# A change to a kernel

A Trainium2 kernel in raw Bass. Each change is traced through the code before it is run; then its result is given, and at the end why.

## The inputs

The reference program's inputs, by name, type and shape:

~~~text
L0_attn_x: float32 [16, 256, 128]
L0_attn_a_log: float32 [128, 16]
L0_attn_b: float32 [128, 16]
L0_attn_c: float32 [128, 16]
L0_attn_dt_w: float32 [128, 128]
L0_attn_dt_b: float32 [128]
L0_attn_conv_w: float32 [128, 1, 3]
L0_attn_conv_b: float32 [128]
L0_ffn_ln_g: float32 [128]
L0_ffn_ln_b: float32 [128]
L0_ffn_Wq: float32 [128, 1024]
L0_ffn_Wk: float32 [128, 1024]
L0_ffn_Wv: float32 [128, 1024]
L0_ffn_q_scale: float32 [16, 1, 64]
L0_ffn_k_scale: float32 [16, 1, 64]
L0_ffn_Wo: float32 [1024, 128]
L0_ffn_gate_w: float32 [128, 8]
L0_ffn_gate_b: float32 [8]
L0_ffn_w1: float32 [8, 128, 512]
L0_ffn_b1: float32 [8, 512]
L0_ffn_w2: float32 [8, 512, 128]
L0_ffn_b2: float32 [8, 128]
~~~

## The kernel

This version passes the check below. Parts that the changes do not touch are left out, as marked.

~~~python
from contextlib import ExitStack
import numpy as np
import concourse.bass as bass
from concourse import mybir
from concourse.alu_op_type import AluOpType as ALU
F32 = mybir.dt.float32
F16 = mybir.dt.float16
BF16 = mybir.dt.bfloat16
ACT = mybir.ActivationFunctionType
AX = mybir.AxisListType
NSEQ, SEQ, D = 16, 256, 128
P = 128
T = SEQ // P
H, DH = 16, 64
HD = H * DH
NE, FF = 8, 512
FC = FF // P
DS = 16
# ... lines 19 to 22 left out
NJ = 4 * T
NT = 5 * T
WS = 64.0
LN_EPS, L2_EPS = 1e-5, 1e-12
QK_SCALE = 10.0
DT_MIN, DT_MAX = 0.001, 0.1
# ... lines 29 to 31 left out
KN = 4
# ... lines 33 to 35 left out
def build(nc, x, a_log, b, c, dt_w, dt_b, conv_w, conv_b, ln_g, ln_b, Wq, Wk, Wv, q_scale, k_scale,
          Wo, gate_w, gate_b, w1, b1, w2, b2, out):
    ctx = ExitStack()
    with ctx:
# ... lines 40 to 48 left out
        wh = sb("wh", [P, 3 * HD], F16)
        wl = sb("wl", [P, 3 * HD], F16)
        w1h = sb("w1h", [P, NE * FF], F16)
        w1l = sb("w1l", [P, NE * FF], F16)
# ... lines 53 to 56 left out
        dtwT = sb("dtwT", [P, D])
        b1r = sb("b1r", [NE * FC, P])
        b1c = sb("b1c", [P, NE * FC])
        cols = sb("cols", [P, 8])
# ... lines 61 to 76 left out
        xin = sb("xin", [P, T, D])
        xn = sb("xn", [P, T, D])
        z = sb("z", [P, T, D])
# ... lines 80 to 91 left out
        raw = sb("raw", [P, NJ, 512])
        sq = sb("sq", [P, 2, 512])
        ssq = sb("ssq", [P, NJ * 8])
        nve = sb("nve", [P, NJ * 8])
        nln = sb("nln", [P, NJ * 8])
        ny = sb("ny", [P, NJ * 8])
        nu = sb("nu", [P, NJ * 8])
        nw = sb("nw", [P, NJ * 8])
        nr = sb("nr", [P, NJ * 8])
        Qs = sb("Qs", [P, T, H // 2, 4, DH], F16)
        Kh = sb("Kh", [P, T, H, 2, DH], F16)
        Kl = sb("Kl", [P, T, HD], F16)
        QT = sb("QT", [P, H, SEQ], F16)
        KT = sb("KT", [P, H, SEQ], F16)
        KL = sb("KL", [P, H // 2, SEQ], F16)
        Vh = sb("Vh", [P, T, HD], F16)
        Vl = sb("Vl", [P, T, HD], F16)
# ... lines 109 to 115 left out
        On = sb("On", [P, 2, T, GH * DH])
        OT = sb("OT", [P, HD // P, SEQ])
# ... lines 118 to 125 left out
        z2 = sb("z2", [P, T, D])
# ... lines 127 to 136 left out
        hid = sb("hid", [P, 2, FC, SEQ])
        acc = sb("acc", [P, T, D])
        aexp = sb("aexp", [P, DS, SEQ])
# ... lines 140 to 153 left out
        er = sb("er", [P, T])
        e1 = sb("e1", [P, T, D])
        e2 = sb("e2", [P, T, D])
        xy = sb("xy", [P, T, D])
        fin = sb("fin", [P, T, D])
# ... lines 159 to 166 stand in the diff
        sum_b = bank[4:6]
        misc_b = bank[6:8]
        names = """d_small d_w d_w1 d_w2 d_wo d_rows x_loaded xres_loaded fin_free
            const_pool const_vec w_high w_low w1_high w1_low setup_tr setup_vec setup_act
            g_vec g_act g_tr
            qk_ready qk_raw qk_sq qk_sum qc_done q_norm q_hi q_lo n_vec n_act k_norm k_hi k_lo
# ... lines 173 to 179 left out
        S = {n: sem(n) for n in names}
        (d_small, d_w, d_w1, d_w2, d_wo, d_rows, x_loaded, xres_loaded, fin_free,
         const_pool, const_vec, w_high, w_low, w1_high, w1_low, setup_tr, setup_vec, setup_act,
         g_vec, g_act, g_tr,
         qk_ready, qk_raw, qk_sq, qk_sum, qc_done, q_norm, q_hi, q_lo, n_vec, n_act, k_norm, k_hi, k_lo,
# ... lines 185 to 199 left out
        def bodies(eng, prologue, body, tail):
            prologue()
            body(0, older=False, old=False, new=True, newer=True)
            body(1, older=False, old=True, new=True, newer=True)
            with eng.Fori(2, NSEQ - 2) as i:
                body(i, older=True, old=True, new=True, newer=True)
            body(NSEQ - 2, older=True, old=True, new=True, newer=False)
            body(LAST, older=True, old=True, new=False, newer=False)
            tail()
        def from_one(eng, semaphore, value):
            if not isinstance(value, int) or value > 0:
                eng.wait_ge(semaphore, value)
        def pt_copied(s, h):
            on_act = sum(n in PT_ACT for n in range(h + 1))
# ... lines 214 to 219 stand in the diff
            def load_x(s):
                if not isinstance(s, int) or s > 0:
                    sp.wait_ge(g_vec, (s - 1) * KG + 10)
                sp.dma_start(xin[:, :, :], tiles(x[s])).then_inc(x_loaded, 16)
            def load_xres(s):
                if not isinstance(s, int) or s > 0:
                    sp.wait_ge(xb_done, s)
                sp.dma_start(xres[:, :, :], tiles(x[s])).then_inc(xres_loaded, 16)
# ... lines 228 to 237 stand in the diff
                for n, src in enumerate((ln_g, ln_b, dt_b, conv_b)):
                    sp.dma_start(cols[:, n:n + 1], src.unsqueeze(1)).then_inc(d_small, 16)
                sp.dma_start(cols[:, 4:7], conv_w.rearrange("p a k -> p (a k)")).then_inc(d_small, 16)
                sp.dma_start(grow[:, :], ln_g.partition_broadcast(P)).then_inc(d_small, 16)
                sp.dma_start(brow[:, :], ln_b.partition_broadcast(P)).then_inc(d_small, 16)
                sp.dma_start(gbrow[:, :], gate_b.partition_broadcast(P)).then_inc(d_small, 16)
                sp.dma_start(crow[:, :], q_scale.rearrange("h a d -> (h a d)").partition_broadcast(P)
# ... lines 245 to 260 stand in the diff
                    store_out(i - 2)
            def tail():
                store_out(LAST - 1)
                store_out(LAST)
                sp.wait_ge(fin_free, 16 * (NSEQ + 1))
            bodies(sp, prologue, body, tail)
        @block.tensor
        def _(pe):
            mm, tr = nc.tensor.matmul, nc.tensor.transpose
            def turn(s):
                pe.wait_ge(g_vec, s * KG + 20)
                for t in range(T):
                    tr(misc_b[0][:, t * P:(t + 1) * P], xn[:, t, :], ident[:, :])
                for t in range(T):
                    last = tr(misc_b[0][:, SEQ + t * P:SEQ + (t + 1) * P], z[:, t, :], ident[:, :])
                last.then_inc(g_tr, 1)
            def split(dst, s, t, w0, ready):
                hi, lo = hTh[:, t * P:(t + 1) * P], hTl[:, t * P:(t + 1) * P]
                mm(dst, hi, wh[:, w0:w0 + 512], start=True, stop=False)
                mm(dst, lo, wh[:, w0:w0 + 512], start=False, stop=False)
                mm(dst, hi, wl[:, w0:w0 + 512], start=False, stop=True).then_inc(ready, 1)
            def project(s, j):
                if j == 0:
                    pe.wait_ge(g_vec, (s + 1) * KG)
                if j >= 2:
                    pe.wait_ge(qk_raw, s * NJ + j - 1)
                t, w = divmod(j, 4)
                split(misc_b[j % 2][:, :], s, t, w * 512, qk_ready)
            def project_v(s, j):
                if j == 0:
                    pe.wait_ge(qk_raw, (s + 1) * NJ)
                    from_one(pe, o_vec, (s - 1) * KO)
                if j >= 2:
                    pe.wait_ge(v_lo, s * 2 * T + j - 1)
                t, w = divmod(j, 2)
                split(misc_b[j % 2][:, :], s, t, 2 * HD + w * 512, v_ready)
            def turn_qk(s, n):
                if n < 4:
                    pe.wait_ge(k_hi, s * 2 * T + n + 1)
                elif n < 8:
                    pe.wait_ge(q_lo, s * 2 * T + n - 3)
                else:
                    pe.wait_ge(k_lo, s * 2 * T + 2 * (n - 7))
                if n >= 2:
                    pe.wait_ge(t_done, s * NT + n - 1)
                dst = turn_b[n % 2][:, :].bitcast(F16)
                for m in range(8):
                    if n < 8:
                        t, h = (n % 4) // 2, (n % 2) * 8 + m
                    if 4 <= n < 8:
                        src = Qs[:, t, h // 2, 2 * (h % 2):2 * (h % 2) + 2, :].rearrange("p a d -> p (a d)")
                    elif n < 4:
                        src = Kh[:, t, h, :, :].rearrange("p a d -> p (a d)")
                    else:
                        src = Kl[:, n - 8, m * P:(m + 1) * P]
                    last = tr(dst[:, m * P:(m + 1) * P], src, ident16[:, :])
                last.then_inc(t_ready, 1)
            def scores(s, h, before):
                if h == 0:
                    pe.wait_ge(t_done, (s + 1) * NT)
                if h < 2 and before:
                    pe.wait_ge(gelu_done, (s - 1) * NE * FC - 2 * (1 - h))
                if h >= 2:
                    pe.wait_ge(ex_done, s * 2 * H + 2 * (h - 1))
                o, p0 = score_b[h % 2], DH * (h % 2)
                for t in range(T):
# ... lines 327 to 330 left out
                    mm(dst, q[p0:p0 + DH, :], KL[p0:p0 + DH, h // 2, 0:keys], start=False, stop=False)
                    last = mm(dst[:, t * P:keys], identb[:, :], maskb[:, :], start=False, stop=True)
                last.then_inc(sc_ready, 1)
            def turn_p(s, h):
                pe.wait_ge(p_lo, s * H + h + 1)
                dst = turn_b[h % 2][:, :].bitcast(F16)
                for n, src in enumerate((Ph, Pl)):
# ... lines 338 to 341 left out
            def weigh(s, h, before):
# ... lines 343 to 353 left out
                for t in range(T):
                    dst = sum_b[g % 2][:, (t * GH + h % GH) * DH:(t * GH + h % GH + 1) * DH]
                    terms = [(a, kb) for kb in range(t + 1) for a in ((0, Vh), (0, Vl), (1, Vh))]
                    for n, ((half, v), kb) in enumerate(terms):
                        last = mm(dst, PT[:, h % 2, half, t + kb, :], v[:, kb, h * DH:(h + 1) * DH],
# ... lines 359 to 367 left out
            def output(s, part, before=True):
                o0, o1 = misc_b
                if part < T:
                    t = part
# ... lines 372 to 375 left out
                    for m in range(HD // P):
                        last = mm(sum_b[1][:, t * P:(t + 1) * P], OT[:, m, t * P:(t + 1) * P],
                                  wos[:, m, :], start=(m == 0), stop=(m == HD // P - 1))
                    if t == T - 1:
                        last.then_inc(wo_ready, 1)
                elif part == 2:
# ... lines 382 to 386 left out
                elif part == 3:
# ... lines 388 to 392 left out
                elif part == 4:
# ... lines 394 to 403 left out
            def expert_up(s, e):
                if e == 0:
                    pe.wait_ge(o_vec, s * KO + 13)
                for q in (2 * e, 2 * e + 1):
                    if q >= 2:
                        pe.wait_ge(gelu_done, s * NE * FC + 2 * (q - 1))
                    for m in range(2):
                        f = (2 * q + m) * P
                        dst = score_b[q % 2][:, m * SEQ:(m + 1) * SEQ]
                        mm(dst, w1h[:, f:f + P], h2h[:, :], start=True, stop=False)
                        mm(dst, w1h[:, f:f + P], h2l[:, :], start=False, stop=False)
                        last = mm(dst, w1l[:, f:f + P], h2h[:, :], start=False, stop=True)
                    last.then_inc(w1_ready, 1)
            def expert_down(s, e):
                pe.wait_ge(gelu_done, s * NE * FC + FC * (e + 1))
                if e >= 2:
                    pe.wait_ge(acc_done, s * NE * T + T * (e - 1))
                for t in range(T):
                    for m in range(FC):
                        last = mm(sum_b[e % 2][:, t * P:(t + 1) * P], hid[:, e % 2, m, t * P:(t + 1) * P],
                                  w2s[:, e * FC + m, :], start=(m == 0), stop=(m == FC - 1))
                    last.then_inc(w2_ready, 1)
            def step_sizes(s):
                pe.wait_ge(c_vec, s * KC + 3)
                pe.wait_ge(v_lo, (s + 1) * 2 * T)
                mm(misc_b[1][:, 0:SEQ], dtwT[:, :], xf[:, :], start=True, stop=True).then_inc(dt_ready, 1)
# ... lines 430 to 435 left out
            def heads(i, k, old, older):
                if 1 <= k < H:
                    scores(i, k, older)
                if 5 <= k < H + 5:
                    weigh(i, k - 5, older)
                if 3 <= k < H + 3:
                    turn_p(i, k - 3)
                if k in (10, 14, 18):
                    turn_o(i, (k - 10) // GH)
                if k == 21:
# ... lines 446 to 468 stand in the diff
                for k in range(H + 1):
                    heads(i, k, old, older)
                    if old and k in (1, 2):
                        output(i - 1, k - 1, older)
                    if old and k == 4:
                        turn_y(i - 1)
                    if old and k == 7:
                        output(i - 1, 2)
                    if new and 2 <= k < 2 + NJ:
# ... lines 478 to 480 left out
                    if old and k == 10:
                        if new:
                            pe.wait_ge(qk_raw, (i + 2) * NJ - 1)
                        output(i - 1, 3)
                    if old and k == 14:
                        if new:
                            pe.wait_ge(qk_raw, (i + 2) * NJ)
# ... lines 488 to 490 left out
                    if old and k == 15:
# ... lines 492 to 495 left out
                if old:
                    pe.wait_ge(ex_done, (i + 1) * 2 * H)
                for m in range(NE + 2):
                    for k in (H + 1 + 2 * m, H + 2 + 2 * m):
                        heads(i, k, old, older)
                        if old and k % 2 == 1 and m < NE:
# ... lines 502 to 507 stand in the diff
                        expert_down(i - 1, m - 1)
                    if new and m == 3:
                        project_v(i + 1, 2)
                        project_v(i + 1, 3)
                    if new and 2 <= m < 7:
                        turn_qk(i + 1, 2 * m - 4)
                        turn_qk(i + 1, 2 * m - 3)
                    if new and m == 6:
                        if newer:
                            pe.wait_ge(v_lo, (i + 2) * 2 * T)
                            turn(i + 2)
                        step_sizes(i + 1)
            def tail():
# ... lines 521 to 523 left out
                for part in range(2, 4):
                    output(LAST, part)
# ... lines 526 to 534 left out
        def _(act):
            fn = nc.scalar.activation
# ... lines 537 to 540 left out
            def inverse_root(semaphore, at, src, ln, dst, eps):
                fn(ln, src, ACT.Ln, bias=eps).then_inc(semaphore, 1)
                act.wait_ge(semaphore, at + 1)
                fn(dst, ln, ACT.Exp, scale=-0.5).then_inc(semaphore, 1)
            def norm(s, n):
                act.wait_ge(g_vec, s * KG + (4, 14)[n])
                inverse_root(g_act, s * KGA + 2 * n, gmv[:, :, 1], gln[:, :], gy[:, :], eps_ln[:, :])
            def copy_raw(s, j):
                act.wait_ge(qk_ready, s * NJ + j + 1)
                fn(raw[:, j, :], misc_b[j % 2][:, :], ACT.Copy).then_inc(qk_raw, 1)
            def norm_qk(s):
                act.wait_ge(qk_sum, (s + 1) * NJ)
                inverse_root(n_act, s * 2, ssq[:, :], nln[:, :], ny[:, :], eps_l2[:, :])
            def v_high(s, j):
                t, w = divmod(j, 2)
                act.wait_ge(v_ready, s * 2 * T + j + 1)
                if j == 0:
                    from_one(act, pv_done, s * H)
                fn(Vh[:, t, w * 512:(w + 1) * 512], misc_b[j % 2][:, :], ACT.Copy,
                   scale=1.0 / WS).then_inc(v_hi, 1)
            def copy_turned(s, n):
                act.wait_ge(t_ready, s * NT + n + 1)
                dst, src = turned(n)
                fn(dst, src, ACT.Copy).then_inc(t_done, 1)
            def k_high(s, n):
                t, w = divmod(n, 2)
                act.wait_ge(k_norm, s * 2 * T + n + 1)
# ... lines 568 to 573 stand in the diff
            def copy_output(s):
                act.wait_ge(wo_ready, s + 1)
                fn(z2[:, :, :].rearrange("p t d -> p (t d)"), sum_b[1][:, 0:SEQ], ACT.Copy).then_inc(wo_copied, 1)
            def gate_exps(s):
                act.wait_ge(o_vec, s * KO + 17)
                for t in range(T):
                    fn(ge[:, t, :], gl[:, t, :], ACT.Exp, accum_out=gs[:, t:t + 1]).then_inc(o_act, 1)
            def exps(s, h):
                act.wait_ge(mx_done, (s * H + h + 1) * T)
                if h < 3:
                    from_one(act, p_lo, s * H)
                else:
                    act.wait_ge(p_lo, s * H + h - 2)
                for t in range(T):
                    keys = (t + 1) * P
                    fn(P32[:, h % 3, t * P:t * P + keys], score_b[h % 2][:, t * P:t * P + keys], ACT.Exp,
                       bias=mx[:, h % 2, t:t + 1],
                       accum_out=rs[:, h // GH, t, h % GH:h % GH + 1]).then_inc(ex_done, 1)
            def copy_pt(s, h):
                act.wait_ge(pt_ready, s * H + h + 1)
                from_one(act, pv_done, s * H + h - 1)
                fn(PT[:, h % 2, :, :, :].rearrange("p a b q -> p (a b q)"),
                   turn_b[h % 2][:, :].bitcast(F16)[:, 0:6 * P], ACT.Copy).then_inc(pt_act, 1)
            def copy_ot(s, g):
                act.wait_ge(ot_ready, s * NG + g + 1)
                if g == 0:
                    from_one(act, wo_ready, s)
                fn(OT[:, 2 * g:2 * g + 2, :].rearrange("p m q -> p (m q)"), sum_b[g % 2][:, :],
                   ACT.Copy).then_inc(ot_done, 1)
            def decay(s, d):
                if d == 0:
                    act.wait_ge(c_vec, s * KC + 5)
                fn(aexp[:, d, :], dt[:, :], ACT.Exp, scale=negA[:, d:d + 1]).then_inc(a_done, 1)
            def step_tanh(s):
                act.wait_ge(dt_ready, s + 1)
                fn(th[:, :], misc_b[1][:, 0:SEQ], ACT.Tanh, bias=half_dtb[:, :], scale=0.5
                   ).then_inc(tanh_done, 1)
            def gelus(s, e):
                for q in (2 * e, 2 * e + 1):
# ... lines 613 to 615 left out
                    for m in range(2):
                        f = 2 * q + m
                        fn(hid[:, e % 2, f % FC, :], score_b[q % 2][:, m * SEQ:(m + 1) * SEQ],
                           ACT.Gelu_apprx_tanh, bias=b1c[:, f:f + 1], scale=1.0 / WS).then_inc(gelu_done, 1)
            def last_norm(s):
                act.wait_ge(e_vec, s * KE + 4)
                inverse_root(e_act, s * 2, emv[:, :, 1], eln[:, :], ey[:, :], eps_ln[:, :])
            def prologue():
                with_exp_and_ln()
# ... lines 625 to 653 stand in the diff
            def heads(i, k):
                if k - 4 in PT_ACT:
                    copy_pt(i, k - 4)
                if k in (11, 15, 19):
                    copy_ot(i, (k - 11) // GH)
                if k == 21:
                    copy_ot(i, NG - 1)
            def body(i, older, old, new, newer):
                for k in range(H + 1):
# ... lines 663 to 665 left out
                    if new and 3 <= k < 3 + NJ:
                        copy_raw(i + 1, k - 3)
                    heads(i, k)
                    if old and k == 3:
# ... lines 670 to 672 left out
                    if newer and k == 3:
                        norm(i + 2, 0)
                    if old and k == 4:
                        root_o(i - 1)
                    if newer and k == 10:
                        norm(i + 2, 1)
                    if old and k == 12:
                        gate_exps(i - 1)
                    if new and k == 12:
# ... lines 682 to 687 stand in the diff
                    if new and 1 <= m < 3:
                        k_high(i + 1, 2 * m - 2)
                        k_high(i + 1, 2 * m - 1)
                    if new and 3 <= m < 8:
                        copy_turned(i + 1, 2 * m - 6)
                        copy_turned(i + 1, 2 * m - 5)
                    for k in (H + 1 + 2 * m, H + 2 + 2 * m):
                        heads(i, k)
                    if old and m < NE:
# ... lines 697 to 707 left out
                    gelus(LAST, e)
                with_exp_and_ln()
                last_norm(LAST)
            bodies(act, prologue, body, tail)
# ... lines 712 to 721 stand in the diff
                nc.gpsimd.tensor_tensor(raw[:, 4 * t + w, :], raw[:, 4 * t + w, :],
                                        crow[:, w * 512:(w + 1) * 512], ALU.mult).then_inc(qc_done, 1)
            def q_low(s, n):
                t, w = divmod(n, 2)
                pool.wait_ge(q_hi, s * 2 * T + n + 1)
                pair = Qs[:, t, 4 * w:4 * w + 4, :, :]
# ... lines 728 to 753 stand in the diff
                                        ).then_inc(p_lo, 1)
            def x_bias(s):
                pool.wait_ge(xres_loaded, 16 * (s + 1))
                from_one(pool, xy_done, s)
                nc.gpsimd.tensor_tensor(xb[:, :, :], xres[:, :, :],
                                        brow[:, :].unsqueeze(1).broadcast_to([P, T, D]), ALU.add
                                        ).then_inc(xb_done, 1)
            def prologue():
# ... lines 762 to 765 left out
                                        base=0, pattern=[[-1, P]], channel_multiplier=1
                                        ).then_inc(const_pool, 1)
                nc.gpsimd.affine_select(out=mask[:, :], in_=mask[:, :], compare_op=ALU.is_ge, fill=MASKED,
                                        base=0, pattern=[[-1, P]], channel_multiplier=1
# ... lines 770 to 788 stand in the diff
                        x_bias(i - 1)
                    if new and 4 <= k < 4 + NJ:
                        square(i + 1, k - 4)
                    if 2 <= k:
                        p_low(i, k - 2)
                if new:
                    for n in range(2 * T):
                        k_unit(i + 1, n)
                    for n in range(2 * T):
                        q_scaled(i + 1, n)
# ... lines 799 to 802 left out
                    for n in range(2 * T):
                        k_low(i + 1, n)
# ... lines 805 to 808 left out
        def _(dve):
            V = nc.vector
            def root_step(n, semaphore, done, root_ready, ve, y0, a, b_, dst, src, eps):
                if n == 0:
                    dve.wait_ge(semaphore, done)
                    V.tensor_scalar(ve, src, eps, None, ALU.add).then_inc(semaphore, 1)
                    dve.wait_ge(*root_ready)
                    dve.wait_ge(semaphore, done + 1)
                    V.scalar_tensor_tensor(a, y0, -0.5, ve, ALU.mult, ALU.mult).then_inc(semaphore, 1)
                elif n == 1:
                    dve.wait_ge(semaphore, done + 2)
                    V.tensor_tensor(b_, a, y0, ALU.mult).then_inc(semaphore, 1)
                else:
                    dve.wait_ge(semaphore, done + 3)
                    V.scalar_tensor_tensor(dst, b_, 1.5, y0, ALU.add, ALU.mult).then_inc(semaphore, 1)
# ... lines 824 to 826 left out
            def aggregate(semaphore, done, st6, mv):
                dve.wait_ge(semaphore, done)
# ... lines 829 to 831 left out
            def normalise(semaphore, done, dst, src, mv, r):
                dve.wait_ge(semaphore, done)
                for t in range(T):
                    V.tensor_scalar(dst[:, t, :], src(t), mv[:, t, 0:1], r[:, t:t + 1],
                                    ALU.subtract, ALU.mult).then_inc(semaphore, 1)
            def g_step(s, n):
                at = s * KG
                if n < 12:
                    src = (lambda t: xin[:, t, :]) if n < 6 else (lambda t: xn[:, t, :])
                    at += 10 * (n // 6)
                if n in (0, 6):
                    if n == 0:
                        dve.wait_ge(x_loaded, 16 * (s + 1))
                    else:
                        dve.wait_ge(g_vec, at)
                    stats(g_vec, src, gst)
                elif n in (1, 7):
                    aggregate(g_vec, at + 2, gst, gmv)
                elif n in (2, 3, 4, 8, 9, 10):
                    root_step(n % 6 - 2, g_vec, at + 4, (g_act, s * KGA + 2 + 2 * (n // 6)), gve[:, :],
                              gy[:, :], gu[:, :], gw[:, :], gr[:, :], gmv[:, :, 1], LN_EPS)
                elif n in (5, 11):
                    normalise(g_vec, at + 8, (xn, z)[n // 6], src, gmv, gr)
                elif n == 12:
                    dve.wait_ge(g_tr, s + 1)
                    V.tensor_copy(xnT[:, 1:SEQ + 1], misc_b[0][:, 0:SEQ]).then_inc(g_vec, 1)
                    V.tensor_scalar(hT[:, :], misc_b[0][:, SEQ:2 * SEQ], lng, lnb, ALU.mult, ALU.add
                                    ).then_inc(g_vec, 1)
                elif n == 13:
                    dve.wait_ge(g_vec, at + 22)
                    V.tensor_copy(hTh[:, :], hT[:, :]).then_inc(g_vec, 1)
                else:
                    dve.wait_ge(g_vec, at + 23)
                    V.tensor_tensor(hTl[:, :], hT[:, :], hTh[:, :], ALU.subtract).then_inc(g_vec, 1)
            def qk_sums(s, j):
                dve.wait_ge(qk_sq, s * NJ + j + 1)
                V.tensor_reduce(ssq[:, j * 8:(j + 1) * 8], sq[:, j % 2, :].rearrange("p (h d) -> p h d", d=DH),
                                AX.X, ALU.add).then_inc(qk_sum, 1)
            def q_high(s, n):
                t, w = divmod(n, 2)
                dve.wait_ge(q_norm, s * 2 * T + n + 1)
                V.tensor_copy(Qs[:, t, 4 * w:4 * w + 4, 0:4:3, :],
                              raw[:, 4 * t + w, :].rearrange("p (a h d) -> p a h d", h=2, d=DH)).then_inc(q_hi, 1)
            def norm_step(s, n):
                if n == 0:
                    dve.wait_ge(qk_sum, (s + 1) * NJ)
                from_zero = s * KN
                if n == 0:
                    V.tensor_scalar(nve[:, :], ssq[:, :], L2_EPS * WS * WS, None, ALU.add).then_inc(n_vec, 1)
                    dve.wait_ge(n_act, s * 2 + 2)
                    dve.wait_ge(n_vec, from_zero + 1)
                    V.scalar_tensor_tensor(nu[:, :], ny[:, :], -0.5, nve[:, :], ALU.mult, ALU.mult
                                           ).then_inc(n_vec, 1)
                elif n == 1:
                    dve.wait_ge(n_vec, from_zero + 2)
                    V.tensor_tensor(nw[:, :], nu[:, :], ny[:, :], ALU.mult).then_inc(n_vec, 1)
                else:
                    dve.wait_ge(n_vec, from_zero + 3)
                    V.scalar_tensor_tensor(nr[:, :], nw[:, :], 1.5, ny[:, :], ALU.add, ALU.mult
                                           ).then_inc(n_vec, 1)
# ... lines 892 to 897 left out
            def maxima(s, h):
                dve.wait_ge(sc_ready, s * H + h + 1)
# ... lines 900 to 902 left out
            def p_high(s, h):
                dve.wait_ge(ex_done, s * 2 * H + 2 * h + 2)
                from_one(dve, pt_ready, s * H + h - 1)
                V.tensor_copy(Ph[:, h % 2, :], P32[:, h % 3, :]).then_inc(p_hi, 1)
            def copy_pt(s, h):
                dve.wait_ge(pt_ready, s * H + h + 1)
# ... lines 909 to 911 left out
            def inverse_sums(s, g):
                dve.wait_ge(ex_done, s * 2 * H + 2 * GH * (g + 1))
                V.reciprocal(rr[:, g % 2, :], rs[:, g, :, :].rearrange("p t h -> p (t h)")).then_inc(rr_done, 1)
            def divide(s, g):
                dve.wait_ge(rr_done, s * NG + g + 1)
                dve.wait_ge(pv_done, s * H + GH * (g + 1))
# ... lines 918 to 921 left out
            def o_step(s, n):
# ... lines 923 to 942 left out
                elif n == 8:
                    dve.wait_ge(o_vec, at + 12)
                    V.tensor_tensor(h2l[:, :], h2T[:, :], h2h[:, :], ALU.subtract).then_inc(o_vec, 1)
# ... lines 946 to 961 left out
                elif n == 13:
                    dve.wait_ge(o_vec, at + 18)
                    for t in range(T):
                        V.tensor_scalar(gate[:, t, 0:NE], ge[:, t, :], grs[:, t:t + 1], None, ALU.mult
# ... lines 966 to 973 left out
            def add_expert(s, e, t):
# ... lines 975 to 980 left out
                V.scalar_tensor_tensor(acc[:, t, :], sum_b[e % 2][:, t * P:(t + 1) * P],
                                       gate[:, t, e:e + 1], acc[:, t, :], ALU.mult, ALU.add
                                       ).then_inc(acc_done, 1)
            def convolve(s, n):
                if n == 0:
                    V.tensor_scalar(cv[:, 0, :], xnT[:, 1:SEQ + 1], cols[:, 5:6], cb, ALU.mult, ALU.add
                                    ).then_inc(c_vec, 1)
                else:
                    dve.wait_ge(c_vec, s * KC + n)
                    V.scalar_tensor_tensor((cv[:, 1, :], xf[:, :])[n - 1], xnT[:, 2 * n - 2:2 * n - 2 + SEQ],
                                           cols[:, 2 * n + 2:2 * n + 3], cv[:, n - 1, :], ALU.mult, ALU.add
                                           ).then_inc(c_vec, 1)
            def step_inputs(s, n):
                if n == 0:
                    dve.wait_ge(tanh_done, s + 1)
                    half = 0.5 * (DT_MAX - DT_MIN)
                    V.tensor_scalar(dt[:, :], th[:, :], half, half + DT_MIN, ALU.mult, ALU.add
                                    ).then_inc(c_vec, 1)
                else:
                    dve.wait_ge(c_vec, s * KC + 4)
                    V.tensor_tensor(u[:, :], dt[:, :], xf[:, :], ALU.mult).then_inc(c_vec, 1)
            def scan(s, d):
# ... lines 1003 to 1005 left out
                from_one(dve, y_done, s * DS + d - 1)
                V.tensor_tensor_scan(st[:, d % 2, :], aexp[:, d, :], u[:, :], 0.0, ALU.mult, ALU.add
                                     ).then_inc(scan_done, 1)
            def add_state(s, d):
                dve.wait_ge(scan_done, s * DS + d + 1)
                if d == 0:
                    V.tensor_scalar(y[:, :], st[:, 0, :], bc[:, 0:1], None, ALU.mult).then_inc(y_done, 1)
                else:
                    dve.wait_ge(y_done, s * DS + d)
                    V.scalar_tensor_tensor(y[:, :], st[:, d % 2, :], bc[:, d:d + 1], y[:, :],
                                           ALU.mult, ALU.add).then_inc(y_done, 1)
            def e_step(s, n):
# ... lines 1018 to 1028 left out
                elif n == 6:
                    dve.wait_ge(e_vec, at + 10)
                    V.tensor_tensor(e2[:, :, :], e1[:, :, :],
                                    grow[:, :].unsqueeze(1).broadcast_to([P, T, D]), ALU.mult
# ... lines 1033 to 1038 left out
            def add_y(s):
                dve.wait_ge(xb_done, s + 1)
                dve.wait_ge(y_tr, s + 1)
                from_one(dve, e_vec, s * KE)
                V.tensor_tensor(xy[:, :, :].rearrange("p t d -> p (t d)"), sum_b[1][:, 0:SEQ],
                                xb[:, :, :].rearrange("p t d -> p (t d)"), ALU.add).then_inc(xy_done, 1)
            def prologue():
                V.memset(pad[:, :], 0.0).then_inc(fin_free, 16)
                V.memset(eps_ln[:, :], LN_EPS)
                V.memset(eps_l2[:, :], L2_EPS * WS * WS)
                V.memset(xnT[:, :], 0.0)
                V.memset(gate[:, :, :].rearrange("p t e -> p (t e)"), 0.0)
                dve.wait_ge(const_pool, 4)
                V.tensor_copy(ident16[:, :], ident[:, :]).then_inc(const_vec, 1)
                V.tensor_copy(identb[:, :], ident[:, :]).then_inc(const_vec, 1)
# ... lines 1054 to 1074 stand in the diff
                dve.wait_ge(setup_vec, 3)
                V.tensor_scalar(negA[:, :], spt[:, 3, :], -1.0, None, ALU.mult).then_inc(setup_vec, 1)
# ... lines 1077 to 1095 stand in the diff
            O_AT = {(4, 1): 0, (4, 2): 1, (6, 0): 2, (6, 1): 3, (6, 2): 4, (7, 0): 5, (8, 0): 6, (8, 2): 7,
                    (10, 0): 8, (11, 0): 9, (11, 1): 10, (11, 2): 11, (13, 0): 12, (13, 2): 13, (15, 0): 14,
                    (16, 1): 15}
            N_AT = {(14, 0): 0, (14, 1): 1, (14, 2): 2}
            def body(i, older, old, new, newer):
                def between(k, place):
                    if older and (k, place) in E_AT:
                        e_step(i - 2, E_AT[k, place])
                    if newer and (k, place) in G_AT:
                        g_step(i + 2, G_AT[k, place])
                    if old and (k, place) in O_AT:
# ... lines 1107 to 1109 left out
                for k in range(H + 1):
# ... lines 1111 to 1115 left out
                    if old and k == 6:
# ... lines 1117 to 1122 left out
                    if new and 0 <= j < NJ:
# ... lines 1124 to 1128 left out
                for m in range(NE + 2):
                    if m == 0:
                        p_high(i, H - 1)
                        inverse_sums(i, 2)
                        divide(i, 2)
                        copy_pt(i, H - 3)
                        copy_pt(i, H - 2)
                        inverse_sums(i, 3)
                    if old and m >= 2:
                        add_expert(i - 1, m - 2, 0)
                    if m == 1:
                        copy_pt(i, H - 1)
                    if new and m in (2, 3):
                        q_high(i + 1, 2 * m - 4)
                        q_high(i + 1, 2 * m - 3)
                    if m < NE:
                        scan(i, 2 * m)
                    if old and m >= 2:
                        add_expert(i - 1, m - 2, 1)
                    if m < NE:
                        scan(i, 2 * m + 1)
# ... lines 1150 to 1155 stand in the diff
                    if new and m in (2, 3, 4):
                        convolve(i + 1, m - 2)
                    if newer and m == 7:
                        g_step(i + 2, 12)
                    if m < NE:
                        add_state(i, 2 * m + 1)
                    if newer and m == 7:
                        g_step(i + 2, 13)
                        g_step(i + 2, 14)
# ... lines 1165 to 1183 left out
_FFN = ['ln_g', 'ln_b', 'Wq', 'Wk', 'Wv', 'q_scale', 'k_scale', 'Wo', 'gate_w', 'gate_b', 'w1', 'b1', 'w2', 'b2']
# ... lines 1185 to 1198 left out
~~~

## The check

Each version is built for the chip and then run in the instruction-level simulator with its race detector on. The run must end, and the outputs must be finite and agree with the reference within bounds. A version can fail by a data race, a semaphore race, a deadlock, NaN or inf, wrong values, a read of memory that it has not written, or a refusal by the build. The simulator fills memory that was never written with NaN and refuses most reads of bytes that still belong to an earlier tile.

## Change 1, to the kernel above

~~~diff
--- before.py
+++ after.py
@@ -159,8 +159,9 @@
         xres = sb("xres", [P, T, D])
         xb = sb("xb", [P, T, D])
         krow = sq[:, :, :].rearrange("p a n -> p (a n)")
+        W1COLS = NE // 2 * FF
         W32 = raw[:, 0:6, :].rearrange("p a n -> p (a n)")
-        W132 = aexp[:, :, :].rearrange("p a n -> p (a n)")
+        W132 = hid[:, :, :, :].rearrange("p r c n -> p (r c n)")
         bank = [ctx.enter_context(nc.psum_tensor(f"bank{n}", [P, 512], F32)) for n in range(8)]
         score_b = bank[0:2]
         turn_b = bank[2:4]
@@ -214,6 +215,23 @@
             if h in PT_ACT:
                 return pt_act, s * len(PT_ACT) + on_act
             return pt_dve, s * (H - len(PT_ACT)) + h + 1 - on_act
+        def square_on(eng, ops, s, j):
+            eng.wait_ge(qk_raw, s * NJ + j + 1)
+            from_one(eng, qk_sum, s * NJ + j - 1)
+            ops.tensor_tensor(sq[:, j % 2, :], raw[:, j, :], raw[:, j, :], ALU.mult).then_inc(qk_sq, 1)
+        def over_norm_on(eng, ops, s, n, part, done):
+            t, w = divmod(n, 2)
+            eng.wait_ge(n_vec, (s + 1) * KN)
+            c0 = (2 * t + part) * H + w * 8
+            group = raw[:, 4 * t + 2 * part + w, :].rearrange("p (h d) -> p h d", d=DH)
+            ops.tensor_tensor(group, group, nr[:, c0:c0 + 8].unsqueeze(2).broadcast_to([P, 8, DH]), ALU.mult
+                              ).then_inc(done, 1)
+        def k_low_on(eng, ops, s, n):
+            t, w = divmod(n, 2)
+            eng.wait_ge(k_hi, s * 2 * T + n + 1)
+            ops.tensor_tensor(Kl[:, t, w * 512:(w + 1) * 512].rearrange("p (h d) -> p h d", d=DH),
+                              raw[:, 4 * t + 2 + w, :].rearrange("p (h d) -> p h d", d=DH),
+                              Kh[:, t, w * 8:(w + 1) * 8, 0, :], ALU.subtract).then_inc(k_lo, 1)
         block = ctx.enter_context(nc.Block())
         @block.sync
         def _(sp):
@@ -228,10 +246,17 @@
             def store_out(s):
                 sp.wait_ge(e_vec, (s + 1) * KE)
                 sp.dma_start(tiles(out[s]), fin[:, :, :]).then_inc(fin_free, 16)
+            def load_w1(half):
+                if half == 1:
+                    sp.wait_ge(w1_low, 1)
+                e0 = half * NE // 2
+                sp.dma_start(W132.rearrange("p (e f) -> p e f", e=NE // 2),
+                             w1[e0:e0 + NE // 2].rearrange("e p f -> p e f")).then_inc(d_w1, 16)
             def prologue():
                 load_x(0)
                 for n, w in enumerate((Wq, Wk, Wv)):
                     sp.dma_start(W32[:, n * HD:(n + 1) * HD], w).then_inc(d_w, 16)
+                load_x(1)
                 for dst, src in ((dtw, dt_w), (b1r, b1.rearrange("e (c p) -> (e c) p", p=P)),
                                  (al, a_log), (bs, b), (cs, c), (gws, gate_w), (b2s, b2)):
                     sp.dma_start(dst[:, :], src).then_inc(d_small, 16)
@@ -245,16 +270,16 @@
                               ).then_inc(d_small, 16)
                 sp.dma_start(krow, k_scale.rearrange("h a d -> (h a d)").partition_broadcast(P)
                               ).then_inc(d_small, 16)
-                sp.dma_start(W132.rearrange("p (e f) -> p e f", e=NE),
-                             w1.rearrange("e p f -> p e f")).then_inc(d_w1, 16)
                 sp.dma_start(w2s[:, :, :].rearrange("p (e c) n -> p e c n", e=NE),
                              w2.rearrange("e (c p) n -> p e c n", p=P)).then_inc(d_w2, 16)
                 sp.dma_start(wos[:, :, :], Wo.rearrange("(c p) n -> p c n", p=P)).then_inc(d_wo, 16)
-                load_x(1)
                 load_xres(0)
+                load_w1(0)
             def body(i, older, old, new, newer):
                 if newer:
                     load_x(i + 2)
+                if not old:
+                    load_w1(1)
                 if old:
                     load_xres(i)
                 if older:
@@ -446,23 +471,23 @@
                     turn_o(i, NG - 1)
             def prologue():
                 pe.wait_ge(const_vec, 3)
+                turn(0)
                 pe.wait_ge(d_small, 16 * 17)
                 tr(misc_b[1][:, 0:D], dtw[:, :], ident[:, :])
                 tr(misc_b[1][:, D:D + NE * FC], b1r[:, :], ident[0:NE * FC, 0:NE * FC]).then_inc(setup_tr, 1)
-                turn(0)
                 pe.wait_ge(w_low, 1)
                 pe.wait_ge(setup_vec, 1)
                 for j in range(NJ):
                     project(0, j)
+                pe.wait_ge(w_low, 2)
                 for j in range(2 * T):
                     project_v(0, j)
-                for n in range(NT):
-                    turn_qk(0, n)
                 pe.wait_ge(v_lo, 2 * T)
                 turn(1)
                 step_sizes(0)
+                for n in range(NT):
+                    turn_qk(0, n)
                 scores(0, 0, False)
-                pe.wait_ge(w1_low, 1)
                 pe.wait_ge(d_w2, 16)
                 pe.wait_ge(d_wo, 16)
             def body(i, older, old, new, newer):
@@ -502,6 +527,8 @@
                             expert_up(i - 1, m)
                     if new and m == NE - 1:
                         scores(i + 1, 0, old)
+                    if not old and m == NE + 1:
+                        pe.wait_ge(w1_low, 2)
                     if old and 1 <= m <= NE:
                         if m <= 2:
                             pe.wait_ge(ot_done, i * NG + 2 + m)
@@ -568,6 +595,9 @@
                 fn(Kh[:, t, w * 8:(w + 1) * 8, :, :],
                    raw[:, 4 * t + 2 + w, :].rearrange("p (h d) -> p h d", d=DH).unsqueeze(2)
                    .broadcast_to([P, 8, 2, DH]), ACT.Copy).then_inc(k_hi, 1)
+            def split_w1(half):
+                act.wait_ge(d_w1, 16 * (half + 1))
+                fn(w1h[:, half * W1COLS:(half + 1) * W1COLS], W132, ACT.Copy, scale=WS).then_inc(w1_high, 1)
             def root_o(s):
                 act.wait_ge(o_vec, s * KO + 4)
                 inverse_root(o_act, s * KOA, omv[:, :, 1], oln[:, :], oy[:, :], eps_ln[:, :])
@@ -625,29 +655,28 @@
                 act.wait_ge(const_vec, 3)
                 norm(0, 0)
                 act.wait_ge(d_w, 48)
-                fn(wh[:, :], W32, ACT.Copy, scale=WS).then_inc(w_high, 1)
+                fn(wh[:, 0:2 * HD], W32[:, 0:2 * HD], ACT.Copy, scale=WS).then_inc(w_high, 1)
                 norm(0, 1)
+                fn(wh[:, 2 * HD:3 * HD], W32[:, 2 * HD:3 * HD], ACT.Copy, scale=WS).then_inc(w_high, 1)
                 act.wait_ge(d_small, 16 * 17)
                 fn(spt[:, 0, :], al[:, :], ACT.Abs).then_inc(setup_act, 1)
                 act.wait_ge(setup_act, 1)
                 fn(spt[:, 1, :], spt[:, 0, :], ACT.Exp, scale=-1.0).then_inc(setup_act, 1)
                 act.wait_ge(setup_act, 2)
                 fn(spt[:, 2, :], spt[:, 1, :], ACT.Ln, bias=1.0).then_inc(setup_act, 1)
-                act.wait_ge(w_low, 1)
+                act.wait_ge(w_low, 2)
                 for j in range(NJ):
                     copy_raw(0, j)
                 norm_qk(0)
-                act.wait_ge(d_w1, 16)
-                fn(w1h[:, :], W132, ACT.Copy, scale=WS).then_inc(w1_high, 1)
-                act.wait_ge(setup_vec, 4)
                 for j in range(2 * T):
                     v_high(0, j)
+                norm(1, 0)
+                norm(1, 1)
+                act.wait_ge(setup_vec, 4)
                 for n in range(NT):
                     if n < 2 * T:
                         k_high(0, n)
                     copy_turned(0, n)
-                norm(1, 0)
-                norm(1, 1)
                 with_gelu_and_tanh()
                 step_tanh(0)
                 with_exp_and_ln()
@@ -682,6 +711,8 @@
                         norm_qk(i + 1)
                 with_gelu_and_tanh()
                 for m in range(NE + 2):
+                    if not old and m in (2, 6):
+                        split_w1(m // 4)
                     if new and m in (2, 4):
                         v_high(i + 1, m - 2)
                         v_high(i + 1, m - 1)
@@ -712,10 +743,7 @@
         @block.gpsimd
         def _(pool):
             def square(s, j):
-                pool.wait_ge(qk_raw, s * NJ + j + 1)
-                from_one(pool, qk_sum, s * NJ + j - 1)
-                nc.gpsimd.tensor_tensor(sq[:, j % 2, :], raw[:, j, :], raw[:, j, :], ALU.mult
-                                        ).then_inc(qk_sq, 1)
+                square_on(pool, nc.gpsimd, s, j)
             def q_scaled(s, n):
                 t, w = divmod(n, 2)
                 pool.wait_ge(qk_sq, s * NJ + 4 * t + w + 1)
@@ -728,26 +756,13 @@
                 src = raw[:, 4 * t + w, :].rearrange("p (a h d) -> p a h d", h=2, d=DH)
                 nc.gpsimd.tensor_tensor(pair[:, :, 1:3, :], src, pair[:, :, 0:4:3, :], ALU.subtract
                                         ).then_inc(q_lo, 1)
-            def over_norm(s, n, part, done):
-                t, w = divmod(n, 2)
-                pool.wait_ge(n_vec, (s + 1) * KN)
-                if part == 0:
-                    pool.wait_ge(qc_done, s * 2 * T + n + 1)
-                c0 = (2 * t + part) * H + w * 8
-                group = raw[:, 4 * t + 2 * part + w, :].rearrange("p (h d) -> p h d", d=DH)
-                nc.gpsimd.tensor_tensor(group, group, nr[:, c0:c0 + 8].unsqueeze(2).broadcast_to([P, 8, DH]),
-                                        ALU.mult).then_inc(done, 1)
             def q_unit(s, n):
-                over_norm(s, n, 0, q_norm)
+                pool.wait_ge(qc_done, s * 2 * T + n + 1)
+                over_norm_on(pool, nc.gpsimd, s, n, 0, q_norm)
             def k_unit(s, n):
-                over_norm(s, n, 1, k_norm)
+                over_norm_on(pool, nc.gpsimd, s, n, 1, k_norm)
             def k_low(s, n):
-                t, w = divmod(n, 2)
-                pool.wait_ge(k_hi, s * 2 * T + n + 1)
-                nc.gpsimd.tensor_tensor(
-                    Kl[:, t, w * 512:(w + 1) * 512].rearrange("p (h d) -> p h d", d=DH),
-                    raw[:, 4 * t + 2 + w, :].rearrange("p (h d) -> p h d", d=DH),
-                    Kh[:, t, w * 8:(w + 1) * 8, 0, :], ALU.subtract).then_inc(k_lo, 1)
+                k_low_on(pool, nc.gpsimd, s, n)
             def p_low(s, h):
                 pool.wait_ge(p_hi, s * H + h + 1)
                 nc.gpsimd.tensor_tensor(Pl[:, h % 2, :], P32[:, h % 3, :], Ph[:, h % 2, :], ALU.subtract
@@ -770,19 +785,12 @@
                                         ).then_inc(const_pool, 1)
                 pool.wait_ge(d_small, 16 * 17)
                 pool.wait_ge(setup_vec, 2)
-                for j in range(NJ):
-                    square(0, j)
-                    if j % 4 == 3:
-                        q_scaled(0, 2 * (j // 4))
-                        q_scaled(0, 2 * (j // 4) + 1)
+                for n in range(2 * T):
+                    q_scaled(0, n)
                 for n in range(2 * T):
                     q_unit(0, n)
                 for n in range(2 * T):
                     q_low(0, n)
-                for n in range(2 * T):
-                    k_unit(0, n)
-                for n in range(2 * T):
-                    k_low(0, n)
             def body(i, older, old, new, newer):
                 for k in range(H + 2):
                     if old and k == 0:
@@ -1054,21 +1062,27 @@
                 V.tensor_copy(maskb[:, :], mask[:, :]).then_inc(const_vec, 1)
                 for n in range(12):
                     g_step(0, n)
-                dve.wait_ge(w_high, 1)
-                V.scalar_tensor_tensor(wl[:, :], W32, WS, wh[:, :], ALU.mult, ALU.subtract).then_inc(w_low, 1)
-                dve.wait_ge(setup_tr, 1)
-                dve.wait_ge(d_small, 16 * 17)
-                V.tensor_copy(dtwT[:, :], misc_b[1][:, 0:D])
-                V.tensor_copy(b1c[:, :], misc_b[1][:, D:D + NE * FC]).then_inc(setup_vec, 1)
+                for n, (c0, c1) in enumerate(((0, 2 * HD), (2 * HD, 3 * HD))):
+                    dve.wait_ge(w_high, n + 1)
+                    V.scalar_tensor_tensor(wl[:, c0:c1], W32[:, c0:c1], WS, wh[:, c0:c1],
+                                           ALU.mult, ALU.subtract).then_inc(w_low, 1)
+                    if n == 0:
+                        dve.wait_ge(d_small, 16 * 17)
+                        for part in range(12, 15):
+                            g_step(0, part)
+                        dve.wait_ge(setup_tr, 1)
+                        V.tensor_copy(dtwT[:, :], misc_b[1][:, 0:D])
+                        V.tensor_copy(b1c[:, :], misc_b[1][:, D:D + NE * FC]).then_inc(setup_vec, 1)
                 V.tensor_scalar(half_dtb[:, :], dtb, 0.5, None, ALU.mult)
                 V.tensor_tensor(bc[:, :], bs[:, :], cs[:, :], ALU.mult)
                 V.scalar_tensor_tensor(crow[:, :], crow[:, :], QK_SCALE, krow, ALU.mult, ALU.mult
                                        ).then_inc(setup_vec, 1)
                 dve.wait_ge(setup_vec, 2)
-                for n in range(12, 15):
-                    g_step(0, n)
                 for j in range(NJ):
+                    square_on(dve, V, 0, j)
                     qk_sums(0, j)
+                    if j < 3:
+                        convolve(0, j)
                 dve.wait_ge(setup_act, 3)
                 V.scalar_tensor_tensor(spt[:, 3, :], al[:, :], 0.0, spt[:, 2, :], ALU.max, ALU.add
                                        ).then_inc(setup_vec, 1)
@@ -1077,19 +1091,27 @@
                 for n in range(3):
                     norm_step(0, n)
                 for n in range(2 * T):
-                    q_high(0, n)
+                    over_norm_on(dve, V, 0, n, 1, k_norm)
+                for n in range(2):
+                    g_step(1, n)
                 for j in range(2 * T):
                     v_low(0, j)
-                for n in range(3):
-                    convolve(0, n)
-                for n in range(15):
+                for n in range(2, 12):
                     g_step(1, n)
-                dve.wait_ge(w1_high, 1)
-                V.scalar_tensor_tensor(w1l[:, :], W132, WS, w1h[:, :], ALU.mult, ALU.subtract
-                                       ).then_inc(w1_low, 1)
+                for n in range(2 * T):
+                    q_high(0, n)
+                for n in range(12, 15):
+                    g_step(1, n)
+                for n in range(2 * T):
+                    k_low_on(dve, V, 0, n)
                 maxima(0, 0)
                 step_inputs(0, 0)
                 step_inputs(0, 1)
+            def split_w1(half):
+                dve.wait_ge(w1_high, half + 1)
+                V.scalar_tensor_tensor(w1l[:, half * W1COLS:(half + 1) * W1COLS], W132, WS,
+                                       w1h[:, half * W1COLS:(half + 1) * W1COLS], ALU.mult, ALU.subtract
+                                       ).then_inc(w1_low, 1)
             E_AT = {(1, 0): 0, (1, 2): 1, (3, 0): 2, (3, 1): 3, (3, 2): 4, (4, 0): 5, (5, 0): 6, (5, 2): 7}
             G_AT = {(2, 0): 0, (2, 2): 1, (7, 1): 2, (7, 2): 3, (8, 1): 4, (9, 0): 5, (9, 1): 6, (9, 2): 7,
                     (12, 0): 8, (12, 1): 9, (12, 2): 10}
@@ -1150,6 +1172,8 @@
                         add_state(i, 2 * m)
                     if newer and m == 0:
                         g_step(i + 2, 11)
+                    if not old and m in (2, 6):
+                        split_w1(m // 4)
                     if new and m in (2, 4):
                         v_low(i + 1, m - 2)
                         v_low(i + 1, m - 1)
~~~

### Trace

1. The hunks in order.
- Views: `W132` moves from `aexp` to `hid`; `W1COLS` is new.
- Helpers: `square_on`, `over_norm_on` and `k_low_on` (on sq, raw, nr, Kl; sems qk_sq, k_norm, k_lo).
- SP: `load_w1(half)` on d_w1, with half 1 in the first body; `load_x(1)` earlier.
- PE prologue: `turn(0)` earlier, `w_low` 2 before V, `turn_qk` after `step_sizes(0)`; the w1 wait moves to body 0, m=9.
- ACT: `wh` in two copies; norms of item 1 before `k_high`; `split_w1` at m 2 and 6.
- Pool: thin wrappers; prologue loses squares, K norm and K low.
- DVE: `wl` in two parts, `g_step(0,12..14)` between them; squares, K norm, K low and early convolve; `split_w1` at m 2 and 6.

2. Sizes. `hid` is [128, 2, 4, 256], so 2048 fp32 per partition. `W1COLS` = 8//2*512 = 2048. `e0` is 0 then 4, and `w1[e0:e0+4]` as p,4,512 fills 2048. Destination columns are 0:2048 and 2048:4096 of the 4096 in `w1h`. No buffer grows.

3. Can SP stall at the early `load_x(1)`? It waits for g_vec 10. `g_step(0,0..5)` gives 2+2+4+2 = 10. Those steps need x_loaded 16, `norm(0,0)` (const_vec 3, g_vec 4) and const_pool 4. In the printed lines nothing there needs d_small. The last increments are the normalise that reads xin, so the overwrite is ordered too. The d_small transfers then follow: 7+4+1+3+1+1 = 17, the number awaited.

4. PE start. `turn(0)` needs g_vec 20 and ident (const_vec 3), and writes misc_b[0]. The dtw transposes write misc_b[1] after d_small. DVE runs `wl` part 0, waits for d_small (lng and lnb sit in cols), then `g_step(0,12)` on g_tr 1 reads misc_b[0]. PE may be writing misc_b[1] at that time, which is another bank. DVE then waits for setup_tr before reading misc_b[1]. `project(0,0)` has setup_vec 1 and g_vec 24 in front, so both bank readers are finished.

5. Split weights. Q and K use w*512 with w 0..3, columns 0:2048, exactly part 0, guarded by `w_low` 1. V uses 2048:3072 after `pe.wait_ge(w_low, 2)`. W32 overlaps raw[:,0:6]; could `copy_raw(0,4)` overwrite Wv before DVE reads it? ACT has `act.wait_ge(w_low, 2)` first, and the second `w_high` comes from ACT's copy after `norm(0,1)`, needing only g_vec 14. DVE has issued g_steps 0..11 before its w_high wait, and those need g_act 4 from that same norm. No cycle arises.

6. Squares on DVE. krow overlaps sq; its reader increments setup_vec to 2 and DVE waits for 2 before j=0. j=0: waits qk_raw 1, writes sq[0], qk_sq 1; `qk_sums` waits 1. j=2: waits qk_sum 1 before reusing sq[0]. j=7: waits qk_sum 6. Pool `q_scaled(0,n)` waits qk_sq 1, 2, 5, 6, so its in-place write of raw follows the square of the same group. It has setup_vec 2 for crow.

7. Do mixed incrementers of qk_sq race? DVE supplies 1..8. Pool's first, `square(1,0)`, waits qk_raw 9, which ACT gives after `norm_qk(0)` waited qk_sum 8. All eight DVE increments precede it. For k_norm, DVE gives 4; Pool's fifth waits n_vec 8, produced later on DVE. For k_lo, DVE gives 4 and the same n_vec 8 wait stands before Pool's `k_low(1,0)`. Each set is ordered.

8. Convolve at j<3. `g_step(0,13)` waited g_vec 22, covering xnT and hT. Steps wait c_vec 1 and 2, reaching 3 with xf ready, as `step_sizes(0)` needs. The later overwrite of xnT, `g_step(1,12)`, waits g_tr 2, and PE's `turn(1)` waits v_lo 4, which DVE gives after the convolve.

9. K norm on DVE. `norm_step(0,0..2)` gives n_vec 4 = KN, and `over_norm_on` waits 4. nr columns start at (2t+1)*16+8w and the raw group is 4t+2+w, disjoint from Pool's Q groups. All operands are SBUF and start at partition 0. Pool `q_unit` keeps its qc_done wait in the wrapper.

10. Middle of the prologue across engines. DVE: `g_step(1,0)` needs x_loaded 32, `g_step(1,1)` gives g_vec 28, then v_low 0..3. ACT: `v_high` 0..3, where 2 and 3 need PE after v_lo 1 and 2; DVE supplies these before `g_step(1,2)` asks g_act 6. ACT `norm(1,0)` waits 28, `norm(1,1)` waits 38; DVE's steps 2..7 reach 38 with only g_act 6. gmv is free, since `g_step(0,8)` waited for g_act 4. DVE's step 11 gives 44, which `turn(1)` wants. xn and z of item 0 were read before g_tr 1.

11. The end of the prologue. PE: `turn(1)`, `step_sizes(0)`, then `turn_qk`. n 0..3 wait k_hi n+1; ACT alternates `k_high` and `copy_turned`, so t_done keeps up. n 4..7 wait q_lo; DVE's q_high waits on Pool alone. n=8 and 9 want k_lo 2 and 4; DVE reaches `k_low_on` after g_tr 2, which PE issued before `turn_qk`. `k_low_on` needs k_hi 4, obtained by ACT at n=3 after t_ready 3. No ring closes.
The tanh now waits in misc_b[1] while PE goes on; the next writer is `project(1,1)` in body 0, after `scores(0,2)` waited ex_done 2. ACT runs `step_tanh(0)` before those exps.

12. raw reuse: `copy_raw(1,0)` waits qk_ready 9; PE issued that after t_done 10, which rests on q_lo 4 and k_lo 4. Pool's and DVE's reads are finished.

13. w1 in body 0. ACT m=2: d_w1 16, w1_high 1. DVE m=2: w1_low 1. SP, after `load_x(2)`, waits w1_low 1 and reloads; both readers of half 0 have ended, as w1_low follows w1_high. ACT m=6 waits d_w1 32, DVE m=6 waits w1_high 2 and gives w1_low 2. Between m=2 and m=6 ACT needs `copy_turned(1,0..5)`: q_high(1,·) comes at DVE m 2 and 3, before DVE's second wait. SP owes body 0 nothing after the reload; `load_x(3)` serves body 1 and `load_xres(1)` body 2. `m // 4` gives 0 and 1, and `not old` holds only in body 0.

14. Could a gelu overwrite `hid` while w1 is being split? The first `gelus(0,0)` is in body 1. ACT's own read and DVE's are covered by PE's w1_low 2 at m=9, before `expert_up(0,0)` raises w1_ready; ACT's through the w1_high 2 that DVE waited for. The wait inside `gelus` is in lines left out (613 to 615); the printed `w1_ready` increment is its evident source. The same PE wait protects w1h and w1l. `Copy` sits in every activation table set according to the Trainium skill's ScalarE page, so splitting under the gelu set is sound.

15. Weighing. No fault followed from the printed lines. The riskiest new access is `W132` in `hid`, reloaded mid-kernel and later written by gelu; `sp.wait_ge(w1_low, 1)` and `pe.wait_ge(w1_low, 2)` close it. Residual doubt lies in the omitted waits. The forecast is a pass.

Verdict before the run: it passes the check (chance of passing: 89 in 100).

### Result

The version passed the check.

## Why change 1 passed

A near version failed with a data race:

~~~text
RaceCondition: Single-core race (core 0)
READ(cols) without proper synchronization with prior op WRITE(cols) that updates d_small to 128, but this READ only waited on d_small >= 0. The prior op is SDMA packets on HWDGE queue of SP (qSPDynamicHW) engines 0,1,2,3,4,5,6,7,8,9,10,11,12,13,14,15 (#12 on engine 0).
Prior Instruction I-65 :  SP DMACopy out=[dt.float32@cols_set:[[8, 128], [1, 1]]] in=[dt.float32@in_L0_ffn_ln_g_set:[[1, 128], [1, 1]]] queue=qSPDynamicHW mode=Copy oob_is_err=True cce_op=AluOpType.bypass single_packet=False ant_dge_precooked=True  update:S[d_small]+=16
[cut]
~~~

From that version to this one:

~~~diff
--- before.py
+++ after.py
@@ -1068,8 +1068,8 @@
                                            ALU.mult, ALU.subtract).then_inc(w_low, 1)
                     if n == 0:
+                        dve.wait_ge(d_small, 16 * 17)
                         for part in range(12, 15):
                             g_step(0, part)
                         dve.wait_ge(setup_tr, 1)
-                        dve.wait_ge(d_small, 16 * 17)
                         V.tensor_copy(dtwT[:, :], misc_b[1][:, 0:D])
                         V.tensor_copy(b1c[:, :], misc_b[1][:, D:D + NE * FC]).then_inc(setup_vec, 1)
~~~

The place that could most easily break is the read of `cols` in the moved `g_step(0, 12)`. It scales the transposed `z` with `lng` and `lnb`. In the old kernel the Vector queue reached this step after `dve.wait_ge(d_small, 16 * 17)`. The change pulls it forward, between the two parts of `wl`, so the wait has to come forward too. Here it stands directly before `for part in range(12, 15)`.

In the near version the same wait stood after the loop and after `setup_tr`. The message names a read of `cols` that waited only on `d_small >= 0`, against the ln_g transfer that raises `d_small` to 128. That is the eighth transfer: seven small tensors, then `ln_g` into `cols`, and 8 * 16 = 128. The reading instruction is cut from the message; likely it is the `tensor_scalar` with `lng, lnb`. `dve.wait_ge(g_tr, s + 1)` does not help, since `turn(0)` now precedes PE's own `d_small` wait.

The deciding rule comes from the message and the DMA page: a reader needs the full completion count. All 17 transfers share the semaphore, so only 272 covers them.

The reload of `hid` is closed separately by `sp.wait_ge(w1_low, 1)` and by PE's `w1_low` 2 before the first expert.

The trace in hindsight. The forecast was right. Step 4 decided it: it put `d_small` before `g_step(0,12)` and tied `lng` and `lnb` to `cols`, though step 15 ranked the `hid` reload as riskier. The recounted values agree: 17 transfers, `g_vec` 10, 24, 28, 38 and 44, `g_act` 4 and 6, `t_done` 10, `w1_low` 1 and 2. The binding of `lng` to `cols` rested on left-out lines, and the near message supports it. The place of `project(1,1)` in step 11 and the wait inside `gelus` in step 14 also rested on left-out lines; the pass settles both doubts for the simulator only. A chip run is not run.

To carry over. When a setup step is moved ahead of others on its queue, list every operand it reads, per-partition scalars included, and check that the wait for each operand's DMA moved ahead of it too. A wait on another engine covers that DMA if that engine waited for it first, itself or through a third engine's signal; by itself it does not.
